# A change to a kernel

A Trainium2 kernel in Tile for eight cores. Each change is traced through the code before it is run; then its result is given, and at the end why.

## The inputs

From the reference program:

~~~python
kernel_name = 'mk_decoder_postln_d1_seqx_r4_12008f'
~~~

The reference program's inputs, by name, type and shape, before any split over the cores:

~~~text
x: bfloat16 [16, 256, 256]
ctx_1024: bfloat16 [16, 256, 256]
L0_attn_W_in: bfloat16 [1024, 256]
L0_attn_b_in: bfloat16 [1024]
L0_attn_conv_w: bfloat16 [512, 1, 4]
L0_attn_conv_b: bfloat16 [512]
L0_attn_W_ssm: bfloat16 [32, 512]
L0_attn_b_ssm: bfloat16 [32]
L0_attn_A: bfloat16 [32, 32]
L0_attn_Bv: bfloat16 [32]
L0_attn_Cv: bfloat16 [32]
L0_attn_Dv: bfloat16 [512]
L0_attn_W_out: bfloat16 [256, 512]
L0_attn_b_out: bfloat16 [256]
L0_xattn_Wq: bfloat16 [256, 256]
L0_xattn_bq: bfloat16 [256]
L0_xattn_Wk: bfloat16 [256, 256]
L0_xattn_bk: bfloat16 [256]
L0_xattn_Wv: bfloat16 [256, 256]
L0_xattn_bv: bfloat16 [256]
L0_xattn_Wo: bfloat16 [256, 256]
L0_xattn_bo: bfloat16 [256]
L0_ffn_Wr: bfloat16 [256, 8]
L0_ffn_W1: bfloat16 [8, 256, 1024]
L0_ffn_W2: bfloat16 [8, 1024, 256]
~~~

## The kernel

This version passes the check below. Lines that stand in the diff are not repeated here, as marked.

~~~python
from concourse import mybir
import concourse.bass as bass
F32 = mybir.dt.float32
BF = mybir.dt.bfloat16
I32 = mybir.dt.int32
I16 = mybir.dt.int16
AF = mybir.ActivationFunctionType
OP = mybir.AluOpType
ET = mybir.EngineType
AX = mybir.AxisListType
EPS = 1e-5
CAP = 640.0
def input_shard_spec():
    rows = (("core_a", "core_b", "hbm"), None, None)
# ... lines 15 to 21 stand in the diff
    m = "L0_attn_"
    a = "L0_xattn_"
    f = "L0_ffn_"
    def sb(shape, dt, name, **k):
        return pool.tile(shape, dt, name=name, **k)
    def mm_ps(name, shape=(128, 512), dt=F32):
# ... lines 28 to 72 stand in the diff
    w2 = sb([128, 8, 8, 256], BF, "w2")
# ... lines 74 to 152 stand in the diff
        for c in range(4):
            T.matmul(o, wssmT[:, c, :], xs[:, c, k0::4], start=(c == 0), stop=False)
# ... lines 155 to 299 stand in the diff
    ci = sb([1, 16], I32, "ci")
    V.tensor_scalar(ci[:, 0:8], cnt[0:1, :], 1.0, None, op0=OP.max)
    V.tensor_copy(ci[:, 8:16], off[0:1, :])
    rko = sb([128, 2, 4, 8], F32, "rko")
    V.tensor_tensor(rko[:, 0, :, :], rk[:, 0:32].rearrange("p (j e) -> p j e", e=8), oh[:], op=OP.mult)
    V.tensor_tensor(rko[:, 1, :, :], oh[:], off[:].unsqueeze(1).broadcast_to([128, 4, 8]), op=OP.mult)
    rp = sb([128, 2, 4], F32, "rp")
# ... lines 307 to 324 stand in the diff
    ge = sb([128, 8], F32, "ge")
    gm = sb([128, 8, 8], F32, "gm")
    V.tensor_tensor(gm[:], allc[:], mk[:].unsqueeze(2).broadcast_to([128, 8, 8]), op=OP.mult)
    V.tensor_reduce(ge[:], gm[:].rearrange("p r e -> p e r"), AX.X, OP.add)
    gt = sb([128, 4, 8], F32, "gt")
    V.tensor_tensor(gt[:], oh[:], ge[:].unsqueeze(1).broadcast_to([128, 4, 8]), op=OP.mult)
    gr = sb([128, 4], F32, "gr")
    V.tensor_reduce(gr[:], gt[:], AX.X, OP.add)
    V.tensor_tensor(gr[:], gr[:], rp[:, 0, :], op=OP.add)
    kept = sb([128, 4], F32, "kept")
    V.tensor_scalar(kept[:], gr[:], CAP, None, op0=OP.is_lt)
    cx = sb([128, 4], F32, "cx")
# ... lines 337 to 422 stand in the diff
~~~

## The check

Each version is built for the chip and then run in the instruction-level simulator with its race detector on. The run must end, and the outputs must be finite and agree with the reference within bounds. A version can fail by a data race, a semaphore race, a deadlock, NaN or inf, wrong values, a read of memory that it has not written, or a refusal by the build. The simulator fills memory that was never written with NaN and refuses most reads of bytes that still belong to an earlier tile. Tile gives a tile its slot at its first write; tiles of one tag take their slots in the order in which the code first writes them, while other ready work may be reordered; a deadlock over slots is found when the kernel is built.

## Change 1, to the kernel above

~~~diff
--- before.py
+++ after.py
@@ -15,7 +15,8 @@
     return {"x": rows, "ctx_1024": rows}
 def kernel(tc, ins, outs):
     with tc.sbuf_pool(name="sb", bufs=1) as pool, tc.psum_pool(name="ps", bufs=1) as pp:
-        _body(tc, ins, outs[0], pool, pp)
+        with tc.manual_schedule(engines={ET.PE, ET.Activation, ET.DVE, ET.Pool}):
+            _body(tc, ins, outs[0], pool, pp)
 def _body(tc, ins, out, pool, pp):
     nc = tc.nc
     V, S, T, G, SY = nc.vector, nc.scalar, nc.tensor, nc.gpsimd, nc.sync
@@ -28,45 +29,56 @@
         return pp.tile(list(shape), dt, name=name, tag="mm", bufs=2)
     def sc_ps(name):
         return pp.tile([128, 2, 512], F32, name=name, tag="sc", bufs=2)
-    def av_ps(name, shape=(128, 512), dt=F32):
-        return pp.tile(list(shape), dt, name=name, tag="av", bufs=2)
+    def av_ps(name, shape=(128, 2, 512), dt=F32):
+        return pp.tile(list(shape), dt, name=name, tag="av", bufs=1)
     xf = ins["x"][:, :, :].flatten_outer_dims()
     cf = ins["ctx_1024"][:, :, :].flatten_outer_dims()
+    ones = sb([128, 128], BF, "ones")
+    V.memset(ones[:], 1.0)
     xT = sb([128, 2, 512], BF, "xT")
     SY.dma_start_transpose(out=xT[:], in_=xf)
     winT = sb([128, 2, 1024], BF, "winT")
-    SY.dma_start_transpose(out=winT[:], in_=ins[m + "W_in"][:, :])
-    prb = sb([128, 36], BF, "prb")
-    with nc.allow_non_contiguous_dma(reason="small parameters"):
-        S.dma_start(out=prb[:, 0:8], in_=ins[m + "b_in"][:].rearrange("(c p) -> p c", p=128))
-        S.dma_start(out=prb[:, 8:24].rearrange("p (c k) -> p c k", k=4),
-                    in_=ins[m + "conv_w"][:, 0, :].rearrange("(c p) k -> p c k", p=128))
-        S.dma_start(out=prb[:, 24:28], in_=ins[m + "conv_b"][:].rearrange("(c p) -> p c", p=128))
-        Aw = sb([32, 32], BF, "Aw")
-        G.dma_start(out=Aw[:], in_=ins[m + "A"][:, :])
-        BC = sb([32, 2], BF, "BC")
-        G.dma_start(out=BC[:, 0:1], in_=ins[m + "Cv"][:].unsqueeze(1))
-        G.dma_start(out=BC[:, 1:2], in_=ins[m + "Bv"][:].unsqueeze(1))
-        G.dma_start(out=prb[:, 28:32], in_=ins[m + "Dv"][:].rearrange("(c p) -> p c", p=128))
-        G.dma_start(out=prb[:, 32:34], in_=ins[a + "bq"][:].rearrange("(c p) -> p c", p=128))
-        G.dma_start(out=prb[:, 34:36], in_=ins[a + "bk"][:].rearrange("(c p) -> p c", p=128))
-        bsr = sb([1, 32], BF, "bsr")
-        G.dma_start(out=bsr[:], in_=ins[m + "b_ssm"][:].unsqueeze(0))
+    SY.dma_start_transpose(out=winT[:, :, 0:512], in_=ins[m + "W_in"][0:512, :])
+    SY.dma_start_transpose(out=winT[:, :, 512:1024], in_=ins[m + "W_in"][512:1024, :])
     wssmT = sb([128, 4, 32], BF, "wssmT")
     SY.dma_start_transpose(out=wssmT[:], in_=ins[m + "W_ssm"][:, :])
     woutT = sb([128, 4, 512], BF, "woutT")
     SY.dma_start_transpose(out=woutT[:, :, 0:256], in_=ins[m + "W_out"][:, :])
+    cwb = sb([128, 16], BF, "cwb")
+    pra = sb([12, 128], BF, "pra")
+    prb = sb([10, 128], BF, "prb")
+    Aw = sb([32, 32], BF, "Aw")
+    BC = sb([32, 2], BF, "BC")
+    bsr = sb([1, 32], BF, "bsr")
+    ident = sb([128, 128], BF, "ident")
+    G.affine_select(out=ident[:], in_=ones[:], pattern=[[1, 128]], compare_op=OP.is_equal, fill=0.0,
+                    base=0, channel_multiplier=-1)
+    with nc.allow_non_contiguous_dma(reason="small parameters"):
+        S.dma_start(out=cwb[:].rearrange("p (c k) -> p c k", k=4),
+                    in_=ins[m + "conv_w"][:, 0, :].rearrange("(c p) k -> p c k", p=128))
+        G.dma_start(out=Aw[:], in_=ins[m + "A"][:, :])
+        G.dma_start(out=BC[:, 0:1], in_=ins[m + "Cv"][:].unsqueeze(1))
+        S.dma_start(out=pra[0:8, :], in_=ins[m + "b_in"][:].rearrange("(c p) -> c p", p=128))
+        S.dma_start(out=pra[8:12, :], in_=ins[m + "conv_b"][:].rearrange("(c p) -> c p", p=128))
+        G.dma_start(out=BC[:, 1:2], in_=ins[m + "Bv"][:].unsqueeze(1))
+        G.dma_start(out=bsr[:], in_=ins[m + "b_ssm"][:].unsqueeze(0))
+        G.dma_start(out=prb[0:4, :], in_=ins[m + "Dv"][:].rearrange("(c p) -> c p", p=128))
+        G.dma_start(out=prb[4:6, :], in_=ins[a + "bq"][:].rearrange("(c p) -> c p", p=128))
+        G.dma_start(out=prb[6:8, :], in_=ins[a + "bk"][:].rearrange("(c p) -> c p", p=128))
+        G.dma_start(out=prb[8:10, :], in_=ins[a + "bv"][:].rearrange("(c p) -> c p", p=128))
     ctxT = sb([128, 2, 512], BF, "ctxT")
     SY.dma_start_transpose(out=ctxT[:], in_=cf)
     wT = {}
     for n in ("Wk", "Wv", "Wq", "Wo"):
         wT[n] = sb([128, 2, 256], BF, n + "T")
-        SY.dma_start_transpose(out=wT[n][:], in_=ins[a + n][:, :])
+    SY.dma_start_transpose(out=wT["Wk"][:], in_=ins[a + "Wk"][:, :])
+    rows = sb([128, 2, 256], BF, "rows")
     xn = sb([128, 4, 256], BF, "xn")
     SY.dma_start(out=xn[:], in_=xf.rearrange("(j p) d -> p j d", p=128))
-    rows = sb([128, 3, 256], BF, "rows")
-    for i, n in enumerate((m + "b_out", a + "bo", a + "bv")):
-        SY.dma_start(out=rows[:, i, :], in_=ins[n][:].unsqueeze(0).broadcast_to([128, 256]))
+    SY.dma_start(out=rows[:, 0, :], in_=ins[m + "b_out"][:].unsqueeze(0).broadcast_to([128, 256]))
+    for n in ("Wv", "Wq", "Wo"):
+        SY.dma_start_transpose(out=wT[n][:], in_=ins[a + n][:, :])
+    SY.dma_start(out=rows[:, 1, :], in_=ins[a + "bo"][:].unsqueeze(0).broadcast_to([128, 256]))
     wr = sb([128, 2, 8], BF, "wr")
     SY.dma_start(out=wr[:], in_=ins[f + "Wr"][:, :].rearrange("(k p) e -> p k e", p=128))
     w1 = sb([128, 8, 2, 1024], BF, "w1")
@@ -74,79 +86,112 @@
     for e in range(8):
         SY.dma_start(out=w1[:, e, :, :], in_=ins[f + "W1"][e, :, :].rearrange("(k p) f -> p k f", p=128))
         SY.dma_start(out=w2[:, e, :, :], in_=ins[f + "W2"][e, :, :].rearrange("(k p) d -> p k d", p=128))
-    ones = sb([128, 128], BF, "ones")
-    V.memset(ones[:], 1.0)
-    ident = sb([128, 128], BF, "ident")
-    G.affine_select(out=ident[:], in_=ones[:], pattern=[[1, 128]], compare_op=OP.is_equal, fill=0.0,
-                    base=0, channel_multiplier=-1)
-    tri = sb([128, 128], BF, "tri")
-    G.affine_select(out=tri[:], in_=ones[:], pattern=[[1, 128]], compare_op=OP.is_gt, fill=0.0,
-                    base=0, channel_multiplier=-1)
+    S.preload_act_table(AF.Silu)
     xhp = sb([128, 4, 2, 260], BF, "xhp")
     V.memset(xhp[:, :, :, 0:3], 0.0)
-    kp = sb([128, 384], BF, "kp")
-    V.memset(kp[:], 0.0)
+    vpad = sb([32, 388], BF, "vpad")
+    V.memset(vpad[:, 0:131], 0.0)
+    wrm = mm_ps("wrm")
+    for i in range(20):
+        T.matmul(wrm[:, 0:128], ones[:], ones[:], start=True, stop=True)
+    emask = sb([128, 2], F32, "emask")
+    par = sb([128, 1], I32, "par")
+    G.iota(par[:], [[0, 1]], base=0, channel_multiplier=1)
     vaug = sb([128, 4, 16, 17], BF, "vaug")
     G.memset(vaug[:, :, :, 16:17], 1.0)
-    emask = sb([128, 2], F32, "emask")
-    G.iota(emask[:, 0:1], [[0, 1]], base=0, channel_multiplier=1, allow_small_or_imprecise_dtypes=True)
-    iot = sb([128, 512], I16, "iot")
-    G.iota(iot[:], [[1, 512]], base=0, channel_multiplier=0, allow_small_or_imprecise_dtypes=True)
-    w8 = sb([128, 8], F32, "w8")
-    G.iota(w8[:], [[-1, 8]], base=8, channel_multiplier=0, allow_small_or_imprecise_dtypes=True)
-    pr = sb([128, 36], F32, "pr")
-    V.tensor_copy(pr[:, 0:28], prb[:, 0:28])
+    nhalf = sb([128, 2], F32, "nhalf")
+    G.memset(nhalf[:], -0.5)
+    V.tensor_scalar(par[:], par[:], 16, None, op0=OP.bitwise_and)
+    V.tensor_scalar(emask[:, 1:2], par[:], 1.0 / 16, None, op0=OP.mult)
+    V.tensor_scalar(emask[:, 0:1], emask[:, 1:2], -1.0, 1.0, op0=OP.mult, op1=OP.add)
+    bcf = sb([32, 2], F32, "bcf")
+    vv = sb([32, 256], F32, "vv")
+    pq = [sb([32, 2, 32], F32, f"pq{i}") for i in range(2)]
+    def chain_init():
+        V.tensor_copy(pq[0][:, 1, :], Aw[:])
+        V.transpose(pq[0][:, 0, :], pq[0][:, 1, :])
+        V.tensor_copy(vv[:, 0:1], BC[:, 0:1])
+    def chain(i):
+        n = 1 << i
+        ps = mm_ps("pw_ps")
+        cur, nxt = pq[i % 2], pq[(i + 1) % 2]
+        if n < 128:
+            T.matmul(ps[0:32, 0:32], cur[:, 1, :], cur[:, 0, :], start=True, stop=True)
+            T.matmul(ps[0:32, 32:64], cur[:, 0, :], cur[:, 1, :], start=True, stop=True)
+        T.matmul(ps[0:32, 64:64 + n], cur[:, 1, :], vv[:, 0:n], start=True, stop=True)
+        if n < 128:
+            V.tensor_copy(nxt[:].rearrange("p a b -> p (a b)"), ps[0:32, 0:64])
+        V.tensor_copy(vv[:, n:2 * n], ps[0:32, 64:64 + n])
+    cwf = sb([128, 16], F32, "cwf")
+    V.tensor_copy(cwf[:], cwb[:])
     dg = sb([128, 16, 128], BF, "dg")
-    V.tensor_tensor(dg[:], ident[:].unsqueeze(1).broadcast_to([128, 16, 128]),
-                    prb[:, 8:24].unsqueeze(2).broadcast_to([128, 16, 128]), op=OP.mult)
+    for i in range(8):
+        V.tensor_scalar(dg[:, i, :], ident[:], cwf[:, i:i + 1], None, op0=OP.mult)
+    for i in range(8, 16):
+        S.activation(dg[:, i, :], ident[:], AF.Copy, scale=cwf[:, i:i + 1])
+    chain_init()
+    pr = sb([128, 22], F32, "pr")
+    ps = mm_ps("pr_ps", (128, 1024), BF)
+    T.transpose(ps[:, 0:12], pra[:], ident[0:12, 0:12])
+    V.tensor_copy(pr[:, 0:12], ps[:, 0:12])
     xs = sb([128, 4, 512], BF, "xs")
     sg = sb([128, 4, 512], BF, "sg", tag="sg")
     g = sb([128, 4, 512], BF, "g", tag="g")
-    for c in range(4):
-        ps = mm_ps("xh_ps")
-        for k in range(2):
-            T.matmul(ps[:], winT[:, k, c * 128:c * 128 + 128], xT[:, k, :], start=(k == 0), stop=(k == 1))
-        V.tensor_scalar(xhp[:, c, :, 3:259], ps[:].rearrange("p (b t) -> p b t", b=2), pr[:, c:c + 1], None, op0=OP.add)
-    for c in range(4):
+    def gate(c0):
+        ps = av_ps("gt_ps")
+        for i in range(2):
+            c = c0 + i
+            for k in range(2):
+                T.matmul(ps[:, i, :], winT[:, k, 512 + c * 128:640 + c * 128], xT[:, k, :], start=(k == 0), stop=(k == 1))
+            S.activation(sg[:, c, :], ps[:, i, :], AF.Silu, bias=pr[:, 4 + c:5 + c])
+            chain(c + 4)
+    def conv(c):
         ps = mm_ps("cv_ps")
         for k in range(4):
             T.matmul(ps[:], dg[:, c * 4 + k, :], xhp[:, c, :, k:k + 256], start=(k == 0), stop=(k == 3))
-        S.activation(xs[:, c, :], ps[:], AF.Silu, bias=pr[:, 24 + c:25 + c])
+        S.activation(xs[:, c, :], ps[:], AF.Silu, bias=pr[:, 8 + c:9 + c])
+        V.tensor_tensor(g[:, c, :], xs[:, c, :], sg[:, c, :], op=OP.mult)
+    xhps = [sc_ps("xh_ps") for _ in range(2)]
     for c in range(4):
-        ps = av_ps("gt_ps")
+        ps = xhps[c // 2][:, c % 2, :]
         for k in range(2):
-            T.matmul(ps[:], winT[:, k, 512 + c * 128:640 + c * 128], xT[:, k, :], start=(k == 0), stop=(k == 1))
-        S.activation(sg[:, c, :], ps[:], AF.Silu, bias=pr[:, 4 + c:5 + c])
-        V.tensor_tensor(g[:, c, :], xs[:, c, :], sg[:, c, :], op=OP.mult)
-    bcf = sb([32, 2], F32, "bcf")
+            T.matmul(ps, winT[:, k, c * 128:c * 128 + 128], xT[:, k, :], start=(k == 0), stop=(k == 1))
+        dst = xhp[:, c, :, 3:259]
+        if c % 2:
+            S.activation(dst, ps.rearrange("p (b t) -> p b t", b=2), AF.Identity, bias=pr[:, c:c + 1])
+        else:
+            V.tensor_scalar(dst, ps.rearrange("p (b t) -> p b t", b=2), pr[:, c:c + 1], None, op0=OP.add)
+        chain(c)
+    gate(0)
+    conv(0)
+    conv(1)
+    gate(2)
+    conv(2)
+    conv(3)
+    S.preload_act_table(AF.Exp)
     V.tensor_copy(bcf[:], BC[:])
-    vv = sb([32, 256], F32, "vv")
-    V.tensor_copy(vv[:, 0:1], bcf[:, 0:1])
-    pq = [sb([32, 2, 32], F32, f"pq{i}") for i in range(2)]
-    V.tensor_copy(pq[0][:, 1, :], Aw[:])
-    V.transpose(pq[0][:, 0, :], pq[0][:, 1, :])
-    n = 1
-    i = 0
-    while n < 256:
-        ps = mm_ps("pw_ps")
-        cur, nxt = pq[i % 2], pq[(i + 1) % 2]
-        T.matmul(ps[0:32, 64:64 + n], cur[:, 1, :], vv[:, 0:n], start=True, stop=True)
-        if n < 128:
-            T.matmul(ps[0:32, 0:32], cur[:, 1, :], cur[:, 0, :], start=True, stop=True)
-            T.matmul(ps[0:32, 32:64], cur[:, 0, :], cur[:, 1, :], start=True, stop=True)
-            V.tensor_copy(nxt[:].rearrange("p a b -> p (a b)"), ps[0:32, 0:64])
-        V.tensor_copy(vv[:, n:2 * n], ps[0:32, 64:64 + n])
-        n *= 2
-        i += 1
-    vb = sb([32, 256], BF, "vb")
-    V.tensor_scalar(vb[:], vv[:], bcf[:, 1:2], None, op0=OP.mult)
-    i4 = sb([32, 4, 32], BF, "i4")
-    V.tensor_copy(i4[:], ident[0:32, 0:32].unsqueeze(1).broadcast_to([32, 4, 32]))
-    ps = mm_ps("kr_ps")
-    T.matmul(ps[:, 0:256], i4[:].rearrange("p a b -> p (a b)"), vb[:], start=True, stop=True)
-    for k0 in range(4):
-        q = slice(32 * k0, 32 * k0 + 32)
-        V.tensor_copy(kp[q, 128 + k0:384], ps[q, 0:256 - k0])
+    V.tensor_scalar(vpad[:, 131:387], vv[:], bcf[:, 1:2], None, op0=OP.mult)
+    ps = mm_ps("prb_ps", (128, 1024), BF)
+    T.transpose(ps[:, 0:10], prb[:], ident[0:10, 0:10])
+    V.tensor_copy(pr[:, 12:22], ps[:, 0:10])
+    bqk = sb([128, 6], F32, "bqk")
+    V.tensor_scalar(bqk[:, 0:2], pr[:, 16:18], 0.25, None, op0=OP.mult)
+    for gi in range(2):
+        V.tensor_scalar(bqk[:, 2 + 2 * gi:4 + 2 * gi], emask[:], pr[:, 18 + gi:19 + gi], None, op0=OP.mult)
+    bvc = sb([128, 2, 128], BF, "bvc")
+    for k in range(2):
+        V.tensor_copy(bvc[:, k, :], pr[:, 20 + k:21 + k].broadcast_to([128, 128]))
+    for c in range(4):
+        G.tensor_scalar(woutT[:, c, 256:512], woutT[:, c, 0:256], pr[:, 12 + c:13 + c], None, op0=OP.mult)
+    xb = sb([128, 4, 256], F32, "xb", tag="xb")
+    for j in range(4):
+        G.tensor_tensor(xb[:, j, :], xn[:, j, :], rows[:, 0, :], op=OP.add)
+        G.tensor_tensor(xb[:, j, :], xb[:, j, :], xn[:, j, :], op=OP.add)
+    kT = sb([128, 2, 2, 512], BF, "kT")
+    kps = av_ps("k_ps")
+    for gi in range(2):
+        for k in range(2):
+            T.matmul(kps[:, gi, :], wT["Wk"][:, k, gi * 128:gi * 128 + 128], ctxT[:, k, :], start=(k == 0), stop=(k == 1))
     ps = mm_ps("u_ps")
     for k0 in range(4):
         o = ps[32 * k0:32 * k0 + 32, 0:128]
@@ -155,145 +200,238 @@
         T.matmul(o, bsr[:], ones[0:1, :], start=False, stop=True)
     u = sb([128, 4, 32], BF, "u")
     V.tensor_copy(u[:].rearrange("p a b -> p (a b)"), ps[:, 0:128])
-    ps = mm_ps("s_ps")
+    kr = mm_ps("kr_ps")
+    for k0 in range(4):
+        T.matmul(kr[32 * k0:32 * k0 + 32, 0:384], ident[0:32, 0:32], vpad[:, 3 - k0:387 - k0], start=True, stop=True)
+    kp = sb([128, 384], BF, "kp")
+    S.activation(kp[:], kr[:, 0:384], AF.Copy)
+    for gi in range(2):
+        for eo in range(2):
+            if gi == 0:
+                S.activation(kT[:, gi, eo, :], kps[:, gi, :], AF.Identity, scale=emask[:, eo:eo + 1],
+                             bias=bqk[:, 2 + 2 * gi + eo:3 + 2 * gi + eo])
+            else:
+                V.tensor_scalar(kT[:, gi, eo, :], kps[:, gi, :], pr[:, 18 + gi:19 + gi], emask[:, eo:eo + 1], op0=OP.add, op1=OP.mult)
+    def z_mm(j, ps):
+        for c in range(4):
+            T.matmul(ps, g[:, c, j * 128:j * 128 + 128], woutT[:, c, :], start=(c == 0), stop=(c == 3))
+    z01 = sc_ps("z_ps")
+    z_mm(0, z01[:, 0, :])
+    sps = mm_ps("s_ps")
     for k1 in range(32):
-        T.matmul(ps[:, 0:4], kp[:, 128 - 4 * k1:256 - 4 * k1], u[:, :, k1], start=(k1 == 0), stop=False)
+        T.matmul(sps[:, 0:4], kp[:, 128 - 4 * k1:256 - 4 * k1], u[:, :, k1], start=(k1 == 0), stop=False)
     for k1 in range(32):
-        T.matmul(ps[:, 1:4:2], kp[:, 256 - 4 * k1:384 - 4 * k1], u[:, 0::2, k1], start=False, stop=(k1 == 31))
+        T.matmul(sps[:, 1:4:2], kp[:, 256 - 4 * k1:384 - 4 * k1], u[:, 0::2, k1], start=False, stop=(k1 == 31))
     s = sb([128, 4], F32, "s")
-    V.tensor_copy(s[:], ps[:, 0:4])
-    V.tensor_copy(pr[:, 28:36], prb[:, 28:36])
-    par = sb([128, 1], I32, "par")
-    V.tensor_copy(par[:], emask[:, 0:1])
-    V.tensor_scalar(par[:], par[:], 16, None, op0=OP.bitwise_and)
-    V.tensor_scalar(emask[:, 1:2], par[:], 1.0 / 16, None, op0=OP.mult)
-    V.tensor_scalar(emask[:, 0:1], emask[:, 1:2], -1.0, 1.0, op0=OP.mult, op1=OP.add)
-    kT = sb([128, 2, 2, 512], BF, "kT")
-    for gi in range(2):
-        ps = mm_ps("k_ps")
-        for k in range(2):
-            T.matmul(ps[:], wT["Wk"][:, k, gi * 128:gi * 128 + 128], ctxT[:, k, :], start=(k == 0), stop=(k == 1))
-        for eo in range(2):
-            V.tensor_scalar(kT[:, gi, eo, :], ps[:], pr[:, 34 + gi:35 + gi], emask[:, eo:eo + 1], op0=OP.add, op1=OP.mult)
-    for j in range(4):
+    V.tensor_copy(s[:], sps[:, 0:4])
+    z_mm(1, z01[:, 1, :])
+    for jp in range(2):
         ps = av_ps("v_ps")
-        for k in range(2):
-            T.matmul(ps[:, 0:256], ctxT[:, k, j * 128:j * 128 + 128], wT["Wv"][:, k, :], start=(k == 0), stop=(k == 1))
-        V.tensor_tensor(vaug[:, j, :, 0:16], ps[:, 0:256].rearrange("p (h d) -> p h d", d=16),
-                        rows[:, 2, :].rearrange("p (h d) -> p h d", d=16), op=OP.add)
-    for c in range(4):
-        G.tensor_scalar(woutT[:, c, 256:512], woutT[:, c, 0:256], pr[:, 28 + c:29 + c], None, op0=OP.mult)
-    xb = sb([128, 4, 256], F32, "xb")
-    for j in range(4):
-        V.scalar_tensor_tensor(xb[:, j, :], xn[:, j, :], 2.0, rows[:, 0, :], op0=OP.mult, op1=OP.add)
-    nhalf = sb([128, 1], F32, "nhalf")
-    G.memset(nhalf[:], -0.5)
-    def ln_stats(src, nm):
-        st = sb([128, 6], F32, nm + "st", bufs=2)
-        mv = sb([128, 2], F32, nm + "mv", bufs=2)
+        for i in range(2):
+            for k in range(2):
+                T.matmul(ps[:, i, 0:256], ctxT[:, k, (2 * jp + i) * 128:(2 * jp + i) * 128 + 128], wT["Wv"][:, k, :], start=(k == 0), stop=(k == 1))
+        S.activation(vaug[:, 2 * jp:2 * jp + 2, :, 0:16], ps[:, :, 0:256].rearrange("p j (h d) -> p j h d", d=16), AF.Copy)
+    bo = sb([128, 256], F32, "bo")
+    bop = mm_ps("bo_ps")
+    for k in range(2):
+        T.matmul(bop[:, 0:256], bvc[:, k, :], wT["Wo"][:, k, :], start=(k == 0), stop=(k == 1))
+    def ln_stats(src, mv, i):
+        st = sb([128, 6], F32, "lnst", bufs=3)
         V.bn_stats(out=st[:], in_=src)
-        V.bn_aggr(out=mv[:], in_=st[:])
-        V.tensor_scalar(mv[:, 1:2], mv[:, 1:2], EPS, None, op0=OP.add)
-        G.tensor_tensor(mv[:, 1:2], mv[:, 1:2], nhalf[:], op=OP.pow)
-        return mv
+        V.bn_aggr(out=mv[:, i, :], in_=st[:])
+    def ln_rstd(mv):
+        V.tensor_scalar(mv[:, :, 1], mv[:, :, 1], EPS, None, op0=OP.add)
+        G.tensor_tensor(mv[:, :, 1], mv[:, :, 1], nhalf[:], op=OP.pow)
+    def ln_apply(dst, src, mv, i):
+        V.tensor_scalar(dst, src, mv[:, i, 0:1], mv[:, i, 1:2], op0=OP.subtract, op1=OP.mult)
+    def mv_tile(nm):
+        return sb([128, 2, 2], F32, nm, bufs=2)
     x1 = sb([128, 4, 256], BF, "x1")
     x1b = sb([128, 4, 256], BF, "x1b")
     x1T = sb([128, 2, 512], BF, "x1T")
-    for j in range(4):
-        ps = mm_ps("z_ps")
-        for c in range(4):
-            T.matmul(ps[:], g[:, c, j * 128:j * 128 + 128], woutT[:, c, :], start=(c == 0), stop=(c == 3))
-        pre = sb([128, 256], F32, "pre1", bufs=2)
-        V.scalar_tensor_tensor(pre[:], ps[:, 0:256], s[:, j:j + 1], xb[:, j, :], op0=OP.mult, op1=OP.add)
-        V.tensor_tensor(pre[:], pre[:], ps[:, 256:512], op=OP.add)
-        mv = ln_stats(pre[:], "l1")
-        V.tensor_scalar(x1[:, j, :], pre[:], mv[:, 0:1], mv[:, 1:2], op0=OP.subtract, op1=OP.mult)
-        G.tensor_tensor(x1b[:, j, :], x1[:, j, :], rows[:, 1, :], op=OP.add)
-        pt = av_ps("x1t_ps", (128, 1024), BF)
+    qT = sb([128, 2, 512], BF, "qT")
+    pre1 = sb([128, 4, 256], F32, "pre1", tag="pre1")
+    def ln1_pre(j, z, mv):
+        p = pre1[:, j, :]
+        V.scalar_tensor_tensor(p, z[:, 0:256], s[:, j:j + 1], xb[:, j, :], op0=OP.mult, op1=OP.add)
+        V.tensor_tensor(p, p, z[:, 256:512], op=OP.add)
+        ln_stats(p, mv, j % 2)
+    def x1_tr(b, ps):
+        for i in range(2):
+            for k in range(2):
+                T.transpose(ps[:, k * 256 + i * 128:k * 256 + i * 128 + 128], x1[:, 2 * b + i, k * 128:k * 128 + 128], ident[:])
+    def q_mm(b, gi, ps):
         for k in range(2):
-            T.transpose(pt[:, k * 128:k * 128 + 128], x1[:, j, k * 128:k * 128 + 128], ident[:])
-        S.activation(x1T[:, :, j * 128:j * 128 + 128], pt[:, 0:256].rearrange("p (k t) -> p k t", k=2), AF.Copy)
-    qT = sb([128, 2, 512], BF, "qT")
+            T.matmul(ps, wT["Wq"][:, k, gi * 128:gi * 128 + 128], x1T[:, k, b * 256:b * 256 + 256], start=(k == 0), stop=(k == 1))
+    mva = mv_tile("mv1")
+    ln1_pre(0, z01[:, 0, :], mva)
+    ln1_pre(1, z01[:, 1, :], mva)
+    ln_rstd(mva)
+    V.tensor_tensor(bo[:], bop[:, 0:256], rows[:, 1, :], op=OP.add)
+    z23 = [mm_ps(f"z{j}_ps") for j in (2, 3)]
+    for j in (2, 3):
+        z_mm(j, z23[j - 2][:])
+    for j in (0, 1):
+        ln_apply(x1[:, j, :], pre1[:, j, :], mva, j % 2)
+        G.tensor_tensor(x1b[:, j, :], x1[:, j, :], bo[:], op=OP.add)
+    pt = av_ps("x1t_ps", (128, 2048), BF)
+    x1_tr(0, pt)
+    S.activation(x1T[:, :, 0:256], pt[:, 0:512].rearrange("p (k t) -> p k t", k=2), AF.Copy)
+    qps = sc_ps("q_ps")
+    for gi in range(2):
+        q_mm(0, gi, qps[:, gi, 0:256])
+    S.activation(qT[:, 0, 0:256], qps[:, 0, 0:256], AF.Identity, scale=0.25, bias=bqk[:, 0:1])
+    V.tensor_scalar(qT[:, 1, 0:256], qps[:, 1, 0:256], pr[:, 16 + 1:16 + 2], 0.25, op0=OP.add, op1=OP.mult)
     x2 = sb([128, 4, 256], BF, "x2")
     x2T = sb([128, 2, 512], BF, "x2T")
-    for b in range(2):
-        bs = slice(b * 256, b * 256 + 256)
+    units = [(b, gi, eo, ra) for b in range(2) for gi in range(2) for eo in range(2) for ra in range(2)]
+    sct, pet, avt = {}, {}, {}
+    def scores(i):
+        b, gi, eo, ra = units[i]
+        sct[i] = sc = sc_ps("sc")
+        for kt in range(2):
+            for r2 in range(2):
+                q = slice(32 * (2 * ra + r2), 32 * (2 * ra + r2) + 32)
+                ks = slice(b * 256 + kt * 128, b * 256 + kt * 128 + 128)
+                T.matmul(sc[:, r2, kt * 256:kt * 256 + 256], kT[q, gi, eo, ks], qT[q, gi, b * 256:b * 256 + 256], start=True, stop=True)
+    def expo(i):
+        pet[i] = sb([128, 2, 512], BF, "pexp", bufs=3)
+        S.activation(pet[i][:], sct[i][:], AF.Exp)
+    def avmm(i):
+        b, gi, eo, ra = units[i]
+        if i % 8 == 0:
+            avt[b] = av_ps("av")
+        for r2 in range(2):
+            h = gi * 8 + 2 * (2 * ra + r2) + eo
+            for qt in range(2):
+                for kt in range(2):
+                    T.matmul(avt[b][:, qt, h * 17:h * 17 + 17], pet[i][:, r2, kt * 256 + qt * 128:kt * 256 + qt * 128 + 128],
+                             vaug[:, b * 2 + kt, h, :], start=(kt == 0), stop=(kt == 1))
+    osb = sb([128, 4, 256], BF, "osb")
+    oT = sb([128, 4, 2, 128], BF, "oT")
+    pre2 = sb([128, 4, 256], F32, "pre2", tag="pre1b")
+    mvs = {}
+    otp, wop, x2p = {}, {}, {}
+    lg = sb([128, 4, 8], F32, "lg")
+    def post_norm(b):
+        avv = avt[b][:, :, 0:272].rearrange("p q (h d) -> p q h d", d=17)
+        rz = sb([128, 2, 16], F32, "rz", bufs=2)
+        V.reciprocal(rz[:], avv[:, :, :, 16])
+        V.tensor_tensor(osb[:, 2 * b:2 * b + 2, :].rearrange("p q (h d) -> p q h d", d=16), avv[:, :, :, 0:16],
+                        rz[:].unsqueeze(3).broadcast_to([128, 2, 16, 16]), op=OP.mult)
+    def post_ot(b, eng):
+        ps = mm_ps("ot_ps", (128, 1024), BF)
+        for i in range(2):
+            for k in range(2):
+                T.transpose(ps[:, (2 * i + k) * 128:(2 * i + k) * 128 + 128], osb[:, 2 * b + i, k * 128:k * 128 + 128], ident[:])
+        dst = oT[:, 2 * b:2 * b + 2, :, :].rearrange("p j k t -> p (j k t)")
+        if eng is V:
+            V.tensor_copy(dst, ps[:, 0:512])
+        else:
+            S.activation(dst, ps[:, 0:512], AF.Copy)
+    def post_wo(b):
+        ps = mm_ps("wo_ps")
+        mvs[b] = mv = mv_tile("mv2")
+        for i in range(2):
+            for k in range(2):
+                T.matmul(ps[:, i * 256:i * 256 + 256], oT[:, 2 * b + i, k, :], wT["Wo"][:, k, :], start=(k == 0), stop=(k == 1))
+        V.tensor_tensor(pre2[:, 2 * b:2 * b + 2, :], ps[:].rearrange("p (j d) -> p j d", j=2), x1b[:, 2 * b:2 * b + 2, :], op=OP.add)
+        for i in range(2):
+            ln_stats(pre2[:, 2 * b + i, :], mv, i)
+        ln_rstd(mv)
+        for i in range(2):
+            ln_apply(x2[:, 2 * b + i, :], pre2[:, 2 * b + i, :], mv, i)
+    def post_x2t(b, eng):
+        ps = mm_ps("x2t_ps", (128, 1024), BF)
+        for i in range(2):
+            for k in range(2):
+                T.transpose(ps[:, k * 256 + i * 128:k * 256 + i * 128 + 128], x2[:, 2 * b + i, k * 128:k * 128 + 128], ident[:])
+        dst = x2T[:, :, b * 256:b * 256 + 256]
+        src = ps[:, 0:512].rearrange("p (k t) -> p k t", k=2)
+        if eng is V:
+            V.tensor_copy(dst, src)
+        else:
+            S.activation(dst, src, AF.Copy)
+    def post_lg(b):
+        ps = mm_ps("lg_ps")
+        for i in range(2):
+            j = 2 * b + i
+            for k in range(2):
+                T.matmul(ps[:, i * 8:i * 8 + 8], x2T[:, k, j * 128:j * 128 + 128], wr[:, k, :], start=(k == 0), stop=(k == 1))
+        V.tensor_copy(lg[:, 2 * b:2 * b + 2, :], ps[:, 0:16].rearrange("p (j e) -> p j e", e=8))
+    mvb = mv_tile("mv1")
+    qp1 = {}
+    def f_ln1():
+        for j in (2, 3):
+            ln1_pre(j, z23[j - 2][:], mvb)
+        ln_rstd(mvb)
+        for j in (2, 3):
+            ln_apply(x1[:, j, :], pre1[:, j, :], mvb, j % 2)
+            G.tensor_tensor(x1b[:, j, :], x1[:, j, :], bo[:], op=OP.add)
+    def f_x1t():
+        ps = mm_ps("x1tb_ps", (128, 1024), BF)
+        x1_tr(1, ps)
+        V.tensor_copy(x1T[:, :, 256:512], ps[:, 0:512].rearrange("p (k t) -> p k t", k=2))
+    def f_q():
+        ps = mm_ps("qb_ps")
         for gi in range(2):
-            ps = mm_ps("q_ps")
-            for k in range(2):
-                T.matmul(ps[:, 0:256], wT["Wq"][:, k, gi * 128:gi * 128 + 128], x1T[:, k, bs], start=(k == 0), stop=(k == 1))
-            V.tensor_scalar(qT[:, gi, bs], ps[:, 0:256], pr[:, 32 + gi:33 + gi], 0.25, op0=OP.add, op1=OP.mult)
-    for b in range(2):
-        bs = slice(b * 256, b * 256 + 256)
-        av = [av_ps(f"av{qt}") for qt in range(2)]
-        for gi in range(2):
-            for eo in range(2):
-                for ra in range(2):
-                    sc = sc_ps("sc")
-                    for kt in range(2):
-                        for r2 in range(2):
-                            q = slice(32 * (2 * ra + r2), 32 * (2 * ra + r2) + 32)
-                            ks = slice(b * 256 + kt * 128, b * 256 + kt * 128 + 128)
-                            T.matmul(sc[:, r2, kt * 256:kt * 256 + 256], kT[q, gi, eo, ks], qT[q, gi, bs], start=True, stop=True)
-                    pe = sb([128, 2, 512], BF, "pexp", bufs=3)
-                    S.activation(pe[:], sc[:], AF.Exp)
-                    for r2 in range(2):
-                        h = gi * 8 + 2 * (2 * ra + r2) + eo
-                        for qt in range(2):
-                            for kt in range(2):
-                                T.matmul(av[qt][:, h * 17:h * 17 + 17], pe[:, r2, kt * 256 + qt * 128:kt * 256 + qt * 128 + 128],
-                                         vaug[:, b * 2 + kt, h, :], start=(kt == 0), stop=(kt == 1))
-        for qt in range(2):
-            j = b * 2 + qt
-            avv = av[qt][:, 0:272].rearrange("p (h d) -> p h d", d=17)
-            rz = sb([128, 16], F32, "rz", bufs=2)
-            V.reciprocal(rz[:], avv[:, :, 16])
-            o = sb([128, 256], BF, "o", bufs=2)
-            V.tensor_tensor(o[:].rearrange("p (h d) -> p h d", d=16), avv[:, :, 0:16],
-                            rz[:].unsqueeze(2).broadcast_to([128, 16, 16]), op=OP.mult)
-            pt = mm_ps("ot_ps", (128, 1024), BF)
-            for k in range(2):
-                T.transpose(pt[:, k * 128:k * 128 + 128], o[:, k * 128:k * 128 + 128], ident[:])
-            oT = sb([128, 256], BF, "oT", bufs=2)
-            V.tensor_copy(oT[:], pt[:, 0:256])
-            ps = mm_ps("wo_ps")
-            for k in range(2):
-                T.matmul(ps[:, 0:256], oT[:, k * 128:k * 128 + 128], wT["Wo"][:, k, :], start=(k == 0), stop=(k == 1))
-            pre = sb([128, 256], F32, "pre2", bufs=2)
-            V.tensor_tensor(pre[:], ps[:, 0:256], x1b[:, j, :], op=OP.add)
-            mv = ln_stats(pre[:], "l2")
-            V.tensor_scalar(x2[:, j, :], pre[:], mv[:, 0:1], mv[:, 1:2], op0=OP.subtract, op1=OP.mult)
-            pt = mm_ps("x2t_ps", (128, 1024), BF)
-            for k in range(2):
-                T.transpose(pt[:, k * 128:k * 128 + 128], x2[:, j, k * 128:k * 128 + 128], ident[:])
-            V.tensor_copy(x2T[:, :, j * 128:j * 128 + 128], pt[:, 0:256].rearrange("p (k t) -> p k t", k=2))
-    lg = mm_ps("lg_ps")
-    for j in range(4):
-        for k in range(2):
-            T.matmul(lg[:, j * 8:j * 8 + 8], x2T[:, k, j * 128:j * 128 + 128], wr[:, k, :], start=(k == 0), stop=(k == 1))
-    lgv = lg[:, 0:32].rearrange("p (j e) -> p j e", e=8)
+            q_mm(1, gi, ps[:, gi * 256:gi * 256 + 256])
+            V.tensor_scalar(qT[:, gi, 256:512], ps[:, gi * 256:gi * 256 + 256], pr[:, 16 + gi:17 + gi], 0.25, op0=OP.add, op1=OP.mult)
+    fill = {0: f_ln1, 3: f_x1t, 4: f_q, 7: lambda: post_norm(0), 9: lambda: post_ot(0, V), 10: lambda: post_wo(0),
+            13: lambda: post_x2t(0, V), 14: lambda: post_lg(0)}
+    scores(0)
+    scores(1)
+    for i in range(16):
+        expo(i)
+        if i + 2 < 16:
+            scores(i + 2)
+        avmm(i)
+        if i in fill:
+            fill[i]()
+    post_norm(1)
+    post_ot(1, S)
+    post_wo(1)
+    post_x2t(1, S)
+    post_lg(1)
+    tri = sb([128, 128], BF, "tri")
+    G.affine_select(out=tri[:], in_=ones[:], pattern=[[1, 128]], compare_op=OP.is_gt, fill=0.0,
+                    base=0, channel_multiplier=-1)
+    iot = sb([128, 512], I16, "iot")
+    G.iota(iot[:], [[1, 512]], base=0, channel_multiplier=0, allow_small_or_imprecise_dtypes=True)
+    w8 = sb([128, 8], F32, "w8")
+    G.iota(w8[:], [[-1, 8]], base=8, channel_multiplier=0, allow_small_or_imprecise_dtypes=True)
+    zer = sb([128, 8], F32, "zer")
+    G.memset(zer[:], 0.0)
+    xsT = sb([128, 2, 1024], BF, "xsT")
+    G.memset(xsT[:, :, 512:1024], 0.0)
+    ye = [sb([128, 2, 512], BF, f"ye{i}") for i in range(2)]
+    for t in ye:
+        G.memset(t[:], 0.0)
+    msk = sb([128, 8, 8], F32, "msk")
+    G.iota(msk[:], [[1, 8], [-1, 8]], base=0, channel_multiplier=0, allow_small_or_imprecise_dtypes=True)
+    G.tensor_scalar(msk[:], msk[:], 0.0, None, op0=OP.is_gt)
+    def bc8(t):
+        return t.unsqueeze(2).broadcast_to([128, 4, 8])
     mx = sb([128, 4], F32, "mx")
-    V.tensor_reduce(mx[:], lgv, AX.X, OP.max)
+    V.tensor_reduce(mx[:], lg[:], AX.X, OP.max)
     dl = sb([128, 4, 8], F32, "dl")
-    V.tensor_tensor(dl[:], lgv, mx[:].unsqueeze(2).broadcast_to([128, 4, 8]), op=OP.subtract)
-    el = sb([128, 4, 8], F32, "el")
-    S.activation(el[:], dl[:], AF.Exp)
+    V.tensor_tensor(dl[:], lg[:], bc8(mx[:]), op=OP.subtract)
     e8 = sb([128, 4, 8], F32, "e8")
     V.scalar_tensor_tensor(e8[:], dl[:], 0.0, w8[:].unsqueeze(1).broadcast_to([128, 4, 8]), op0=OP.is_ge, op1=OP.mult)
     m8 = sb([128, 4], F32, "m8")
     V.tensor_reduce(m8[:], e8[:], AX.X, OP.max)
     oh = sb([128, 4, 8], BF, "oh")
-    V.tensor_tensor(oh[:], e8[:], m8[:].unsqueeze(2).broadcast_to([128, 4, 8]), op=OP.is_equal)
+    V.tensor_tensor(oh[:], e8[:], bc8(m8[:]), op=OP.is_equal)
+    el = sb([128, 4, 8], F32, "el")
+    S.activation(el[:], dl[:], AF.Exp)
     rk = mm_ps("rk_ps")
+    for j in range(4):
+        T.matmul(rk[:, 32:40], ones[:], oh[:, j, :], start=(j == 0), stop=(j == 3))
     T.matmul(rk[:, 0:32], tri[:], oh[:].rearrange("p j e -> p (j e)"), start=True, stop=False)
     for q in range(1, 4):
         T.matmul(rk[:, 8 * q:32], ones[:], oh[:, 0:4 - q, :].rearrange("p j e -> p (j e)"), start=False, stop=(q == 3))
-    for j in range(4):
-        T.matmul(rk[:, 32:40], ones[:], oh[:, j, :], start=(j == 0), stop=(j == 3))
     cnt = sb([128, 8], F32, "cnt")
     V.tensor_copy(cnt[:], rk[:, 32:40])
-    zer = sb([128, 8], F32, "zer")
-    G.memset(zer[:], 0.0)
     off = sb([128, 8], F32, "off")
     V.tensor_tensor_scan(off[:], cnt[:], zer[:], 0.0, op0=OP.add, op1=OP.add)
     V.tensor_tensor(off[:], off[:], cnt[:], op=OP.subtract)
@@ -307,18 +445,88 @@
     V.tensor_reduce(rp[:], rko[:], AX.X, OP.add)
     pos = sb([128, 4], F32, "pos")
     V.tensor_tensor(pos[:], rp[:, 0, :], rp[:, 1, :], op=OP.add)
+    P = sb([128, 4, 512], BF, "P", tag="sg")
+    for j in range(4):
+        V.tensor_scalar(P[:, j, :], iot[:], pos[:, j:j + 1], None, op0=OP.is_equal)
+    allc = sb([128, 8, 8], F32, "allc")
+    with tc.collective(replica_groups=[list(range(8))], shared_outs=[allc[:]], sems=1) as cc:
+        (recv,) = cc.sems
+        cc.remote_dma_broadcast_einops(allc[:], cnt[:], remote_sem=recv, repeat="R p f -> S p R f")
+        cc.wait_inc(recv, 16, acquire=[allc[:]])
+    why = "expert counts of 512 tokens, clamped to at least 1, and their prefix sums"
+    regs = {}
+    for eng, et in ((S, ET.Activation), (T, ET.PE), (V, ET.DVE)):
+        _, regs[et] = nc.values_load_multi_w_load_instructions(
+            ci[0:1, 0:16] if eng is V else ci[0:1, 0:8], engines=(et,), min_val=0, max_val=512,
+            skip_runtime_bounds_check_because=why)
+    nPE, nACT, nDVE = [list(regs[e])[0:8] for e in (ET.PE, ET.Activation, ET.DVE)]
+    ofs = list(regs[ET.DVE])[8:16]
+    sT = [T.shape_register(e) for e in range(8)]
+    sS = [S.shape_register(e) for e in range(8)]
+    sV = [V.shape_register(e) for e in range(8)]
+    for h in range(2):
+        es = range(4 * h, 4 * h + 4)
+        T.move_shape([sT[e] for e in es], [[(1, nPE[e])] for e in es])
+        S.move_shape([sS[e] for e in es], [[(1, nACT[e]), (512, 2)] for e in es])
+        V.move_shape([sV[e] for e in es], [[(1, nDVE[e]), (512, 2)] for e in es])
+    xsp = sc_ps("xs_ps")
+    for k in range(2):
+        for j in range(4):
+            T.matmul(xsp[:, k, :], x2[:, j, k * 128:k * 128 + 128], P[:, j, :], start=(j == 0), stop=(j == 3))
+        if k:
+            V.tensor_copy(xsT[:, k, 0:512], xsp[:, k, :])
+        else:
+            S.activation(xsT[:, k, 0:512], xsp[:, k, :], AF.Copy)
+    PT = sb([128, 4, 512], BF, "PT", tag="g")
+    for st in range(4):
+        pt = mm_ps("PT_ps", (128, 1024), BF)
+        for j in range(4):
+            T.transpose(pt[:, j * 128:j * 128 + 128], P[:, j, st * 128:st * 128 + 128], ident[:])
+        S.activation(PT[:, st, :], pt[:, 0:512], AF.Copy)
+    yT = sb([128, 2, 1024], BF, "yT")
+    xe = [sb([128, 2, 512], BF, f"xe{i}") for i in range(3)]
+    he = [sb([128, 8, 512], BF, f"he{i}") for i in range(2)]
+    def load_x(e):
+        V.tensor_copy(xe[e % 3][:], xsT[:, :, bass.ds(ofs[e], 512)])
+    def ffn1(e, q):
+        ps = sc_ps("f1")
+        for i in range(2):
+            ft = 2 * q + i
+            for k in range(2):
+                T.matmul(ps[:, i, :].shape_from_register(sT[e]), w1[:, e, k, ft * 128:ft * 128 + 128],
+                         xe[e % 3][:, k, :].shape_from_register(sT[e]), start=(k == 0), stop=(k == 1))
+        hv = he[e % 2][:, 2 * q:2 * q + 2, :]
+        if q % 2:
+            V.tensor_scalar(hv.shape_from_register(sV[e]), ps[:].shape_from_register(sV[e]), 0.0, None, op0=OP.max)
+        else:
+            S.activation(hv.shape_from_register(sS[e]), ps[:].shape_from_register(sS[e]), AF.Relu)
+    f2p = {}
+    def ffn2(e, dm):
+        if dm == 0:
+            f2p[e] = av_ps("f2")
+        ps = f2p[e]
+        for ft in range(8):
+            T.matmul(ps[:, dm, :].shape_from_register(sT[e]), w2[:, e, ft, dm * 128:dm * 128 + 128],
+                     he[e % 2][:, ft, :].shape_from_register(sT[e]), start=(ft == 0), stop=(ft == 7))
+        if dm == 1:
+            S.activation(ye[e % 2][:].shape_from_register(sS[e]), ps[:].shape_from_register(sS[e]), AF.Copy)
+            V.tensor_copy(yT[:, :, bass.ds(ofs[e], 512)], ye[e % 2][:])
+    load_x(0)
+    load_x(1)
+    for q in range(4):
+        ffn1(0, q)
+    for e in range(8):
+        if e + 2 < 8:
+            load_x(e + 2)
+        for h in range(2):
+            if e + 1 < 8:
+                ffn1(e + 1, 2 * h)
+                ffn1(e + 1, 2 * h + 1)
+            ffn2(e, h)
     sz = sb([128, 4], F32, "sz")
     V.tensor_reduce(sz[:], el[:], AX.X, OP.add)
     pm = sb([128, 4], F32, "pm")
     V.reciprocal(pm[:], sz[:])
-    allc = sb([128, 8, 8], F32, "allc")
-    with tc.collective(replica_groups=[list(range(8))], shared_outs=[allc[:]], sems=1) as cc:
-        (recv,) = cc.sems
-        inc = cc.remote_dma_broadcast_einops(allc[:], cnt[:], remote_sem=recv, repeat="R p f -> S p R f")
-        cc.wait_inc(recv, 16, acquire=[allc[:]])
-    msk = sb([128, 8, 8], F32, "msk")
-    G.iota(msk[:], [[1, 8], [-1, 8]], base=0, channel_multiplier=0, allow_small_or_imprecise_dtypes=True)
-    G.tensor_scalar(msk[:], msk[:], 0.0, None, op0=OP.is_gt)
     pid = V.partition_id()
     mk = sb([128, 8], F32, "mk")
     V.tensor_copy(mk[:].unsqueeze(1), msk[:, bass.ds(pid, 1), :])
@@ -337,86 +545,37 @@
     V.tensor_scalar(cx[:], kept[:], -1.0, 2.0, op0=OP.mult, op1=OP.add)
     cy = sb([128, 4], F32, "cy")
     V.tensor_tensor(cy[:], kept[:], pm[:], op=OP.mult)
-    P = sb([128, 4, 512], BF, "P", tag="sg")
+    xa = sb([128, 4, 256], F32, "xa", tag="xb")
     for j in range(4):
-        V.tensor_scalar(P[:, j, :], iot[:], pos[:, j:j + 1], None, op0=OP.is_equal)
-    xsT = sb([128, 2, 1024], BF, "xsT")
-    G.memset(xsT[:, :, 512:1024], 0.0)
-    for k in range(2):
-        ps = mm_ps("xs_ps")
-        for j in range(4):
-            T.matmul(ps[:], x2[:, j, k * 128:k * 128 + 128], P[:, j, :], start=(j == 0), stop=(j == 3))
-        if k:
-            V.tensor_copy(xsT[:, k, 0:512], ps[:])
-        else:
-            S.activation(xsT[:, k, 0:512], ps[:], AF.Copy)
-    PT = sb([128, 4, 512], BF, "PT", tag="g")
-    yT = sb([128, 2, 1024], BF, "yT")
-    xe = [sb([128, 2, 512], BF, f"xe{i}") for i in range(2)]
-    he = [sb([128, 8, 512], BF, f"he{i}") for i in range(2)]
-    ye = [sb([128, 2, 512], BF, f"ye{i}") for i in range(2)]
-    for t in ye:
-        G.memset(t[:], 0.0)
-    sT = [T.shape_register(e) for e in range(8)]
-    sS = [S.shape_register(e) for e in range(16)]
-    sV = [V.shape_register(e) for e in range(16)]
-    for e in range(8):
-        c1 = ci[0:1, e:e + 1]
-        r = T.value_load(c1, min_val=1, max_val=512)
-        T.move_shape([sT[e]], [[(1, r)]])
-        r = S.value_load(c1, min_val=1, max_val=512)
-        S.move_shape([sS[e], sS[8 + e]], [[(1, r)], [(1, r), (512, 2)]])
-        r = V.value_load(c1, min_val=1, max_val=512)
-        V.move_shape([sV[e], sV[8 + e]], [[(1, r)], [(1, r), (512, 2)]])
-    ofs = [V.value_load(ci[0:1, 8 + e:9 + e], min_val=0, max_val=512) for e in range(8)]
-    for e in range(8):
-        x_, h_, y_ = xe[e % 2], he[e % 2], ye[e % 2]
-        V.tensor_copy(x_[:], xsT[:, :, bass.ds(ofs[e], 512)])
-        for q in range(4):
-            ps = sc_ps("f1")
-            for i in range(2):
-                ft = 2 * q + i
-                for k in range(2):
-                    T.matmul(ps[:, i, :].shape_from_register(sT[e]), w1[:, e, k, ft * 128:ft * 128 + 128],
-                             x_[:, k, :].shape_from_register(sT[e]), start=(k == 0), stop=(k == 1))
-            hv = h_[:, 2 * q:2 * q + 2, :]
-            if q % 2:
-                V.tensor_scalar(hv.shape_from_register(sV[8 + e]), ps[:].shape_from_register(sV[8 + e]), 0.0, None, op0=OP.max)
-            else:
-                S.activation(hv.shape_from_register(sS[8 + e]), ps[:].shape_from_register(sS[8 + e]), AF.Relu)
-        for dm in range(2):
-            ps = av_ps("f2")
-            for ft in range(8):
-                T.matmul(ps[:].shape_from_register(sT[e]), w2[:, e, ft, dm * 128:dm * 128 + 128],
-                         h_[:, ft, :].shape_from_register(sT[e]), start=(ft == 0), stop=(ft == 7))
-            S.activation(y_[:, dm, :].shape_from_register(sS[e]), ps[:].shape_from_register(sS[e]), AF.Copy)
-        V.tensor_copy(yT[:, :, bass.ds(ofs[e], 512)], y_[:])
+        S.activation(xa[:, j, :], x2[:, j, :], AF.Copy, scale=cx[:, j:j + 1])
+    ys = sb([128, 4, 256], BF, "ys")
+    pt = mm_ps("y_ps", (128, 1024), BF)
     for st in range(4):
-        pt = mm_ps("PT_ps", (128, 1024), BF)
-        for j in range(4):
-            T.transpose(pt[:, j * 128:j * 128 + 128], P[:, j, st * 128:st * 128 + 128], ident[:])
-        S.activation(PT[:, st, :], pt[:, 0:512], AF.Copy)
-    ys = sb([128, 4, 256], BF, "ys")
-    for st in range(4):
-        pt = mm_ps("y_ps", (128, 1024), BF)
         for k in range(2):
-            T.transpose(pt[:, k * 128:k * 128 + 128], yT[:, k, st * 128:st * 128 + 128], ident[:])
-        V.tensor_copy(ys[:, st, :], pt[:, 0:256])
-    xa = sb([128, 4, 256], F32, "xa")
+            T.transpose(pt[:, st * 256 + k * 128:st * 256 + k * 128 + 128], yT[:, k, st * 128:st * 128 + 128], ident[:])
+    V.tensor_copy(ys[:, 0:2, :].rearrange("p s d -> p (s d)"), pt[:, 0:512])
+    S.activation(ys[:, 2:4, :].rearrange("p s d -> p (s d)"), pt[:, 512:1024], AF.Copy)
     fin = sb([128, 4, 256], BF, "fin")
+    pre3 = sb([128, 4, 256], F32, "pre3", tag="pre1")
     of = out[:, :, :].flatten_outer_dims().rearrange("(r j p) d -> p r j d", r=8, p=128)
-    for j in range(4):
-        G.tensor_scalar(xa[:, j, :], x2[:, j, :], cx[:, j:j + 1], None, op0=OP.mult)
-        ps = av_ps("un_ps")
-        for st in range(4):
-            T.matmul(ps[:, 0:256], PT[:, st, j * 128:j * 128 + 128], ys[:, st, :], start=(st == 0), stop=(st == 3))
-        pre = sb([128, 256], F32, "pre3", bufs=2)
-        V.scalar_tensor_tensor(pre[:], ps[:, 0:256], cy[:, j:j + 1], xa[:, j, :], op0=OP.mult, op1=OP.add)
-        mv = ln_stats(pre[:], "l3")
-        V.tensor_scalar(fin[:, j, :], pre[:], mv[:, 0:1], mv[:, 1:2], op0=OP.subtract, op1=OP.mult)
-        every = sb([128, 8, 256], BF, f"every{j}")
+    for jp in range(2):
+        mv = mv_tile("mv3")
+        for i in range(2):
+            j = 2 * jp + i
+            ps = mm_ps("un_ps")
+            for st in range(4):
+                T.matmul(ps[:, 0:256], PT[:, st, j * 128:j * 128 + 128], ys[:, st, :], start=(st == 0), stop=(st == 3))
+            V.scalar_tensor_tensor(pre3[:, j, :], ps[:, 0:256], cy[:, j:j + 1], xa[:, j, :], op0=OP.mult, op1=OP.add)
+            ln_stats(pre3[:, j, :], mv, i)
+        ln_rstd(mv)
+        for i in range(2):
+            j = 2 * jp + i
+            ln_apply(fin[:, j, :], pre3[:, j, :], mv, i)
+        every = sb([128, 8, 2, 256], BF, f"every{jp}")
         with tc.collective(replica_groups=[list(range(8))], shared_outs=[every[:]], sems=1) as cc:
             (recv,) = cc.sems
-            cc.remote_dma_broadcast_einops(every[:], fin[:, j, :], remote_sem=recv, repeat="R p f -> S p R f")
+            cc.remote_dma_broadcast_einops(every[:].rearrange("p r j d -> p r (j d)"), fin[:, 2 * jp:2 * jp + 2, :].rearrange("p j d -> p (j d)"),
+                                           remote_sem=recv, repeat="R p f -> S p R f")
             cc.wait_inc(recv, 16, acquire=[every[:]])
-        SY.dma_start(out=of[:, :, j, :], in_=every[:])
+        for i in range(2):
+            SY.dma_start(out=of[:, :, 2 * jp + i, :], in_=every[:, :, i, :])
~~~

### Trace

1. Hunks, in order.
- The body is wrapped in `tc.manual_schedule` for PE, Activation, DVE and Pool.
- `av` becomes one slot of [128,2,512]. Loads are reordered and small parameters arrive as rows in `pra`/`prb`.
- The power chain is interleaved with projection, gate and convolution (`mm`, `sc`, `av`).
- `vpad` replaces the shifted copies. The bias bv moves into `bo`.
- LN is paired. Attention is pipelined with `fill`.
- Routing, the count collective, register loads and the expert pipeline move, with three `xe`.
- The tail has paired outputs, and `xa` and `pre3` share tags.

2. PSUM. `mm` is 2 × 1 bank, `sc` is 2 × 2 and `av` is 1 × 2, so 8 banks. `x1t_ps` (128, 2048) BF is 4096 bytes, which fits the `av` slot.

3. Parameters. `pra` rows 0..7 are b_in and 8..11 conv_b. After the transpose, xh uses `pr[:, c]`, gate `4 + c` and conv `8 + c`, which match. `prb` gives Dv at 12..15, bq at 16..17, bk at 18..19 and bv at 20..21, and every use has that index. All 12 and 10 rows are written by DMA before the transposes. Counts 12 and 10 are even, so the 2-byte transposes end on whole words.

4. Power chain. `chain(0..3)` runs in the xh loop and `chain(4..7)` in the gates. Trip 0 has n=1 and writes `vv[:, 1:2]`; trip 4 has n=16; trip 7 has n=128, skips the squares and writes `vv[:, 128:256]`. Trip 6 writes `pq[1]`, which trip 7 reads. Columns 64..191 stay in one bank, and every group is a single start/stop matmul.

5. Is `kp` the same? The old row q held v[j-128-k0] at column j. The new one reads `vpad[3-k0+j]`, with v starting at 131, so v[j-128-k0]. For k0=3, j=0 it reads column 0; for k0=0, j=383 it reads 386. Columns 0..130 are zeroed and 131..386 written; 387 is unwritten and unread. The four matmuls use distinct quadrants and one row tile.

6. bv. The softmax weights sum to 1, so bv passes through Wo. `bvc` broadcasts bv as lhsT, giving bv·WoT in every row, and `rows[:, 1, :]` is now a's bo. `x1b` adds `bo`. The two kT forms agree: k·emask + emask·bk and (k+bk)·emask.

7. Can program order deadlock over slots?
- `sc`: xhps take both slots; `z01` follows the first and `qps` the second. `scores(0)` waits for `ln1_pre(0/1)`, `scores(1)` for the q copies; both are earlier in V/S order.
- `mm`: u, kr, s, bo, z2, z3. z3 needs bo released; the line `V.tensor_tensor(bo[:], bop` precedes it and depends on PE work already issued. z2/z3 are freed by `f_ln1` at i=0, before x1tb at i=3.
- `av`: gates, k, v, v, x1t, av(0). The kT reads on S and V are issued before the v matmuls and need only earlier work.

No back edge appears.

8. Attention trips. At i=0, `expo(0)`, `scores(2)` (slot 0 freed by expo(0)), `avmm(0)`. At i=6, `scores(8)` needs qT columns 256.., written by `f_q` at i=4. At i=15 no scores remain. In scores, r2 selects both row tile and bank, so different row tiles do not share a bank. Each av group closes before the next `start` in its bank.

9. Layouts. `oT` slot (2i+k)*128 matches `oT[:, 2b+i, k, :]`. In x1 and x2 transposes, k*256+i*128 matches `(k t)`. The logits give columns i*8.

10. Bank sharing between engines. `y_ps` is one bank read by V and S, and `f_q` alternates PE and V in one bank. Each is a single Tile tensor, whose same-bank accesses from two engines are serialized. kT and q halves lie in different banks.

11. `rk`. The count group (32:40) finishes first. The `tri` matmul's start then clears bits of the bank, not data, as the Trainium skill's PSUM page states. Columns 0:32 are set again and accumulate; `cnt` is intact.

12. Experts. Before e=0, x(0), x(1) and ffn1(0). At e=0, load_x(2) fills xe[2]. At e=3, load_x(5) overwrites xe[2], last read by ffn1(2), issued earlier. At e=7 only ffn2 remains. he[(e+1)%2] was last read by ffn2(e-1), issued earlier. f2 for e+1 waits for S's copy of e, which precedes the later relus in S order. Shapes: sT is n; sS and sV are n × 2 with step 512, matching [2,512] operands. `ye` is zeroed by G first, and yT blocks overwrite in ascending order; the last reaches off+512 ≥ 512.

13. Loads of registers: counts come from `ci[:, 0:8]`, offsets from 8:16 on V only. The internals of the multi-load are not printed.

14. SBUF bytes, with 32-byte padding.
- Inputs and weights through `w2`: 86496.
- xhp 4160, vpad 800, emask, par, vaug 2176, nhalf, bcf, vv, pq, cwf, dg: 99456.
- pr 96, xs, sg, g 12288, bqk 32, bvc 512, xb 4096, kT 4096, u 256, kp 768, s 32, bo 1024: 122656.
- LN smalls 288, x1/x1b/x1T/qT 8192, pre1 4096, x2/x2T 4096, pexp 6144, osb/oT 4096, pre2 4096, rz/lg 384: 154048.
- tri, iot, w8, zer 1344, xsT 4096, ye 4096, msk 256, routing smalls 960, allc 256: 165056.
- yT 4096, xe 6144, he 16384, later smalls 640, ys and fin 4096, two `every` 16384: 212800.

The skill's SBUF page gives 224 KiB less 16 KiB, about 212992. It fits by 192 bytes, a thin margin that holds only because xa/xb and pre1/pre3 share tags.

15. Tag reuse. xa follows xb's last read in ln1_pre(3); pre3 follows pre1's last ln_apply; P follows sg, PT follows g. All old readers are issued earlier.

16. Collectives. Every core sends `cnt` before it waits, and `allc` is used later. The pair `every` views (j d)=512 equal to fin's two j rows; the output DMAs use the same j.

17. Operand rules. Pool touches only SBUF (`xb`, `woutT`, pow). S Copy with a per-partition scale takes F32 SBUF values. V reads at most one PSUM tensor per instruction.

18. Forecast: no wrong index, cycle or unwritten read was found. The riskiest access is av(1) reusing the single `av` slot, closed by `7: lambda: post_norm(0)`. The remaining risk is the build: the 192-byte space margin and the multi-load call. A pass is expected.

Verdict before the run: it passes the check (chance of passing: 77 in 100).

### Result

The version passed the check.

## Why change 1 passed

A near version was refused by the build:

~~~text
ValueError: Not enough space for pool "sb" with 211.8125 kb per partition, max_allocated=0 in MemoryType.SB. There was 207.8740234375 kb per partition left
Pool allocated at kernel.py:22
~~~

From that version to this one:

~~~diff
--- before.py
+++ after.py
@@ -184,5 +184,5 @@
     for c in range(4):
         G.tensor_scalar(woutT[:, c, 256:512], woutT[:, c, 0:256], pr[:, 12 + c:13 + c], None, op0=OP.mult)
-    xb = sb([128, 4, 256], F32, "xb")
+    xb = sb([128, 4, 256], F32, "xb", tag="xb")
     for j in range(4):
         G.tensor_tensor(xb[:, j, :], xn[:, j, :], rows[:, 0, :], op=OP.add)
@@ -251,5 +251,5 @@
     x1T = sb([128, 2, 512], BF, "x1T")
     qT = sb([128, 2, 512], BF, "qT")
-    pre1 = sb([128, 4, 256], F32, "pre1")
+    pre1 = sb([128, 4, 256], F32, "pre1", tag="pre1")
     def ln1_pre(j, z, mv):
         p = pre1[:, j, :]
@@ -546,5 +546,5 @@
     cy = sb([128, 4], F32, "cy")
     V.tensor_tensor(cy[:], kept[:], pm[:], op=OP.mult)
-    xa = sb([128, 4, 256], F32, "xa")
+    xa = sb([128, 4, 256], F32, "xa", tag="xb")
     for j in range(4):
         S.activation(xa[:, j, :], x2[:, j, :], AF.Copy, scale=cx[:, j:j + 1])
@@ -557,5 +557,5 @@
     S.activation(ys[:, 2:4, :].rearrange("p s d -> p (s d)"), pt[:, 512:1024], AF.Copy)
     fin = sb([128, 4, 256], BF, "fin")
-    pre3 = sb([128, 4, 256], F32, "pre3", tag="pre1b")
+    pre3 = sb([128, 4, 256], F32, "pre3", tag="pre1")
     of = out[:, :, :].flatten_outer_dims().rearrange("(r j p) d -> p r j d", r=8, p=128)
     for jp in range(2):
~~~

It holds through space in pool `sb`, which is nearly full. The near version was refused: it asked for 211.8125 kb per partition where 207.8740234375 kb was left, 3.94 kb too much.

The deciding line is `xa = sb([128, 4, 256], F32, "xa", tag="xb")`. One such tile is 4 × 256 × 4 = 4096 bytes, or 4 kb. Without the tag, `xa` has its own slot; with it, `xa` takes the slot of `xb`. That leaves 207.8125 kb, or 212800 bytes, against 212863: 63 bytes to spare. The rule that tiles of one tag share slots is Tile's; the limit comes from the message.

The move of `pre3` from tag "pre1b" to "pre1" saves nothing. It already shared a 4096-byte slot with `pre2`, tagged "pre1b"; now it shares one with `pre1`.

Sharing is sound because the old tiles are dead. The last read of `xb` is in `ln1_pre`, called for j = 2 and 3 from `f_ln1`. The last read of `pre1` is `ln_apply(x1[:, j, :], pre1[:, j, :], mvb, j % 2)`. Both stand long before the writes of `xa` and `pre3`.

The other risk was a cycle over the single `av` slot. `7: lambda: post_norm(0)` issues its readers before `avmm(8)` asks for the slot.

The trace in hindsight. The forecast was right. Step 14 decided it: its total of 212800 bytes equals what the message implies, 211.8125 kb less 4 kb. Two of its statements are false. "It fits by 192 bytes": the pool had 212863 bytes, so the margin is 63; step 18 repeats this as "the 192-byte space margin". "holds only because xa/xb and pre1/pre3 share tags": `pre3` fitted equally under "pre1b"; of these two retaggings, only that of `xa` saves bytes. The early subtotal, "86496", can be recounted from the printed tiles, and the total came out exact. Step 13 left the multi-load open; the pass settles that it builds and runs in the simulator, and step 7's slot order likewise. Nothing was run on a chip.

To carry over. When a change brings new buffers into a nearly full pool, add up the bytes per tag, count a retagging as a saving only if it removes or shrinks a slot, and check that the shared slot's old tile has had its last read.
